# Limiting how many indirect gathers the GpSimd queue keeps in flight, in the feature gathers and in the edge-state gathers

A Trainium2 kernel in raw Bass, reviewed for correctness before it was run.

## The reference

~~~python
import numpy as np
import jax
import jax.numpy as jnp
def _softmax(x, axis=-1):
    return jax.nn.softmax(x, axis=axis)
def _gelu(x):
    return jax.nn.gelu(x, approximate=True)
def _silu(x):
    return jax.nn.silu(x)
def _sigmoid(x):
    return jax.nn.sigmoid(x)
def _layernorm(x, axis=-1, eps=1e-05):
    m = jnp.mean(x, axis=axis, keepdims=True)
    v = jnp.var(x, axis=axis, keepdims=True)
    return (x - m) / jnp.sqrt(v + eps)
def _scatter_add(tgt, idx, src, axis=0):
    return tgt.at[idx].add(src)
def _segment_sum(src, seg, n):
    return jax.ops.segment_sum(src, seg, n)
kernel_name = 'mk_gnn_ffn_d1_gnn_r8_6712c6'
def setup_inputs(seed: int=0):
    np.random.seed(seed)
    _w = jnp.asarray
    def _rec_inputs():
        import jax
        import jax.numpy as jnp
        _gk = jax.random.key(seed)
        x = -0.0002117 + 1 * jax.random.normal(jax.random.fold_in(_gk, 1), (12500, 256), jnp.float32)
        src = jax.random.randint(jax.random.fold_in(_gk, 2), (200000,), 0, 12500, jnp.int32)
        dst = jnp.minimum((12500 * jax.random.uniform(jax.random.fold_in(_gk, 3), (200000,)) ** 2.0).astype(jnp.int32), 99999)
        _o = jnp.argsort(dst, stable=True)
        src = src[_o]
        dst = dst[_o]
        edge_weight = jax.random.uniform(jax.random.fold_in(_gk, 12), (200000,), jnp.float32, 0.0, 1)
        return (x, src, dst, edge_weight)
    x, src, dst, edge_weight = _rec_inputs()
    def _L0_gnn_setup():
        import jax, jax.numpy as jnp
        import numpy as np
        N_NODES = 12500
        N_EDGES = 400000
        IN_FEATS = 256
        OUT_FEATS = 256
        key = jax.random.key(seed)
        k1, k2, k3, k4, k5, k6 = jax.random.split(key, 6)
        features = jax.random.normal(k1, (N_NODES, IN_FEATS), dtype=jnp.float32)
        edge_src = jax.random.randint(k2, (N_EDGES,), 0, N_NODES, dtype=jnp.int64)
        edge_dst = jnp.sort(jax.random.randint(k3, (N_EDGES,), 0, N_NODES, dtype=jnp.int64))
        edge_weight = jax.random.uniform(k4, (N_EDGES,), dtype=jnp.float32)
        bound = 1.0 / np.sqrt(IN_FEATS)
        W = jax.random.uniform(k5, (OUT_FEATS, IN_FEATS), dtype=jnp.float32, minval=-bound, maxval=bound)
        b = jax.random.uniform(k6, (OUT_FEATS,), dtype=jnp.float32, minval=-bound, maxval=bound)
        return {'features': features, 'edge_src': edge_src, 'edge_dst': edge_dst, 'edge_weight': edge_weight, 'W': W, 'b': b}
    _L0_gnn_all = _L0_gnn_setup()
    _L0_gnn_in = {k: v for k, v in _L0_gnn_all.items() if k in ('W', 'b')}
    del _L0_gnn_all
    def _L0_ffn_setup():
        import jax, jax.numpy as jnp
        import numpy as np
        B, N, D = (16, 512, 256)
        NUM_EXPERTS, TOP_K, HEADS = (4, 2, 4)
        N_EDGES = 131072
        LN_EPS = 1e-05
        def _layernorm(x, g, b):
            mu = x.mean(-1, keepdims=True)
            var = ((x - mu) ** 2).mean(-1, keepdims=True)
            return (x - mu) * jax.lax.rsqrt(var + LN_EPS) * g + b
        def _forward(x, edge_index, W_gat, att_src, att_dst, b_gat, ln_gamma, ln_beta, W1, b1, W2, b2):
            Bc, Nc, Dc = x.shape
            M = Bc * Nc
            x_flat = x.reshape(M, Dc)
            h = (x_flat @ W_gat).reshape(M, HEADS, NUM_EXPERTS)
            loops = jnp.arange(M, dtype=edge_index.dtype)
            src = jnp.concatenate([edge_index[0], loops])
            dst = jnp.concatenate([edge_index[1], loops])
            a_src = (h * att_src).sum(-1)
            a_dst = (h * att_dst).sum(-1)
            e = jax.nn.leaky_relu(a_src[src] + a_dst[dst], negative_slope=0.2)
            e_max = jax.ops.segment_max(e, dst, num_segments=M)
            ee = jnp.exp(e - e_max[dst])
            denom = jax.ops.segment_sum(ee, dst, num_segments=M)
            alpha = ee / (denom[dst] + 1e-16)
            msg = h[src] * alpha[:, :, None]
            agg = jax.ops.segment_sum(msg, dst, num_segments=M).reshape(M, HEADS * NUM_EXPERTS) + b_gat
            scores = _layernorm(agg, ln_gamma, ln_beta).reshape(M, HEADS, NUM_EXPERTS).mean(1)
            scores = scores.reshape(Bc, Nc, NUM_EXPERTS)
            topk_s, topk_i = jax.lax.top_k(scores, TOP_K)
            w = jax.nn.softmax(topk_s, axis=-1)
            out = jnp.zeros_like(x)
            for ei in range(NUM_EXPERTS):
                g = jnp.where(topk_i == ei, w, 0.0).sum(-1)
                hh = jax.nn.gelu(x @ W1[ei] + b1[ei], approximate=False)
                out = out + g[..., None] * (hh @ W2[ei] + b2[ei])
            return out
        key = jax.random.key(seed)
        ks = jax.random.split(key, 8)
        s = 0.05
        return {'x': jax.random.normal(ks[0], (B, N, D), jnp.float32), 'W_gat': jax.random.normal(ks[1], (D, HEADS * NUM_EXPERTS), jnp.float32) * s, 'att_src': jax.random.normal(ks[2], (HEADS, NUM_EXPERTS), jnp.float32) * s, 'att_dst': jax.random.normal(ks[3], (HEADS, NUM_EXPERTS), jnp.float32) * s, 'b_gat': jnp.zeros((HEADS * NUM_EXPERTS,), jnp.float32), 'ln_gamma': jnp.ones((HEADS * NUM_EXPERTS,), jnp.float32), 'ln_beta': jnp.zeros((HEADS * NUM_EXPERTS,), jnp.float32), 'W1': jax.random.normal(ks[4], (NUM_EXPERTS, D, 2 * D), jnp.float32) * s, 'b1': jnp.zeros((NUM_EXPERTS, 2 * D), jnp.float32), 'W2': jax.random.normal(ks[5], (NUM_EXPERTS, 2 * D, D), jnp.float32) * s, 'b2': jnp.zeros((NUM_EXPERTS, D), jnp.float32), 'edge_index': jax.random.randint(ks[6], (2, N_EDGES), 0, B * N, jnp.int32)}
    _L0_ffn_all = _L0_ffn_setup()
    _L0_ffn_in = {k: v for k, v in _L0_ffn_all.items() if k in ('W_gat', 'att_src', 'att_dst', 'b_gat', 'ln_gamma', 'ln_beta', 'W1', 'b1', 'W2', 'b2', 'edge_index')}
    del _L0_ffn_all
    return {'x': x, 'src': src, 'dst': dst, 'edge_weight': edge_weight, 'L0_gnn_W': _L0_gnn_in['W'], 'L0_gnn_b': _L0_gnn_in['b'], 'L0_ffn_W_gat': _L0_ffn_in['W_gat'], 'L0_ffn_att_src': _L0_ffn_in['att_src'], 'L0_ffn_att_dst': _L0_ffn_in['att_dst'], 'L0_ffn_b_gat': _L0_ffn_in['b_gat'], 'L0_ffn_ln_gamma': _L0_ffn_in['ln_gamma'], 'L0_ffn_ln_beta': _L0_ffn_in['ln_beta'], 'L0_ffn_W1': _L0_ffn_in['W1'], 'L0_ffn_b1': _L0_ffn_in['b1'], 'L0_ffn_W2': _L0_ffn_in['W2'], 'L0_ffn_b2': _L0_ffn_in['b2'], 'L0_ffn_edge_index': _L0_ffn_in['edge_index']}
def reference(x, src, dst, edge_weight, L0_gnn_W, L0_gnn_b, L0_ffn_W_gat, L0_ffn_att_src, L0_ffn_att_dst, L0_ffn_b_gat, L0_ffn_ln_gamma, L0_ffn_ln_beta, L0_ffn_W1, L0_ffn_b1, L0_ffn_W2, L0_ffn_b2, L0_ffn_edge_index):
    import jax
    import jax.numpy as jnp
    def _L0_gnn_ref(features, edge_src, edge_dst, edge_weight, W, b):
        import jax, jax.numpy as jnp
        import numpy as np
        N_NODES = 12500
        N_EDGES = 400000
        IN_FEATS = 256
        OUT_FEATS = 256
        msgs = features[edge_src] * edge_weight[:, None]
        agg = jax.ops.segment_sum(msgs, edge_dst, num_segments=N_NODES, indices_are_sorted=True)
        return jnp.einsum('ni,oi->no', agg, W) + b
    def _L0_ffn_ref(x, W_gat, att_src, att_dst, b_gat, ln_gamma, ln_beta, W1, b1, W2, b2, edge_index):
        import jax, jax.numpy as jnp
        import numpy as np
        B, N, D = (16, 512, 256)
        NUM_EXPERTS, TOP_K, HEADS = (4, 2, 4)
        N_EDGES = 131072
        LN_EPS = 1e-05
        def _layernorm(x, g, b):
            mu = x.mean(-1, keepdims=True)
            var = ((x - mu) ** 2).mean(-1, keepdims=True)
            return (x - mu) * jax.lax.rsqrt(var + LN_EPS) * g + b
        def _forward(x, edge_index, W_gat, att_src, att_dst, b_gat, ln_gamma, ln_beta, W1, b1, W2, b2):
            Bc, Nc, Dc = x.shape
            M = Bc * Nc
            x_flat = x.reshape(M, Dc)
            h = (x_flat @ W_gat).reshape(M, HEADS, NUM_EXPERTS)
            loops = jnp.arange(M, dtype=edge_index.dtype)
            src = jnp.concatenate([edge_index[0], loops])
            dst = jnp.concatenate([edge_index[1], loops])
            a_src = (h * att_src).sum(-1)
            a_dst = (h * att_dst).sum(-1)
            e = jax.nn.leaky_relu(a_src[src] + a_dst[dst], negative_slope=0.2)
            e_max = jax.ops.segment_max(e, dst, num_segments=M)
            ee = jnp.exp(e - e_max[dst])
            denom = jax.ops.segment_sum(ee, dst, num_segments=M)
            alpha = ee / (denom[dst] + 1e-16)
            msg = h[src] * alpha[:, :, None]
            agg = jax.ops.segment_sum(msg, dst, num_segments=M).reshape(M, HEADS * NUM_EXPERTS) + b_gat
            scores = _layernorm(agg, ln_gamma, ln_beta).reshape(M, HEADS, NUM_EXPERTS).mean(1)
            scores = scores.reshape(Bc, Nc, NUM_EXPERTS)
            topk_s, topk_i = jax.lax.top_k(scores, TOP_K)
            w = jax.nn.softmax(topk_s, axis=-1)
            out = jnp.zeros_like(x)
            for ei in range(NUM_EXPERTS):
                g = jnp.where(topk_i == ei, w, 0.0).sum(-1)
                hh = jax.nn.gelu(x @ W1[ei] + b1[ei], approximate=False)
                out = out + g[..., None] * (hh @ W2[ei] + b2[ei])
            return out
        return _forward(x, edge_index, W_gat, att_src, att_dst, b_gat, ln_gamma, ln_beta, W1, b1, W2, b2)
    x = x + _L0_gnn_ref(_layernorm(x, axis=-1), src, dst, edge_weight, L0_gnn_W, L0_gnn_b)
    x = x + _L0_ffn_ref(_layernorm(x, axis=-1)[None], L0_ffn_W_gat, L0_ffn_att_src, L0_ffn_att_dst, L0_ffn_b_gat, L0_ffn_ln_gamma, L0_ffn_ln_beta, L0_ffn_W1, L0_ffn_b1, L0_ffn_W2, L0_ffn_b2, L0_ffn_edge_index)[0]
    return x
_drawn_inputs = setup_inputs
def setup_inputs(seed=0):
    import zlib
    import numpy as np
    out = dict(_drawn_inputs(seed))
    spreads = {'L0_ffn_b_gat': (0.0, 0.1),
     'L0_ffn_ln_gamma': (1.0, 0.2),
     'L0_ffn_ln_beta': (0.0, 0.1),
     'L0_ffn_b1': (0.0, 0.1),
     'L0_ffn_b2': (0.0, 0.1)}
    factors = {}
    for name, (base, spread) in spreads.items():
        noise = np.random.default_rng([zlib.crc32(name.encode()), seed]).standard_normal(out[name].shape)
        drawn = base * np.exp(spread * noise) if base else spread * noise
        out[name] = jnp.asarray(drawn.astype(out[name].dtype))
    for name, factor in factors.items():
        out[name] = (out[name] * factor).astype(out[name].dtype)
    return out
~~~

## The kernel before

This version passed the check below.

Parts that the change does not touch are left out, as marked.

~~~python
from contextlib import ExitStack
import concourse.bass as bass
from concourse import mybir
F32 = mybir.dt.float32
BF16 = mybir.dt.bfloat16
I32 = mybir.dt.int32
ALU = mybir.AluOpType
ACT = mybir.ActivationFunctionType
AX_X = mybir.AxisListType.X
ds = bass.ds
P = 128
NODES = 12500
FEAT = 256
TILES = -(-NODES // P)
NPAD = TILES * P
FULL_TILES = NODES // P
LAST_ROWS = NODES - FULL_TILES * P
CH = 7
CHUNKS = TILES // CH
LN_EPS = 1e-5
EDGES = 200000
ETILES = -(-EDGES // P)
GT = 4
GROUPS = -(-ETILES // GT)
EBLOCKS = -(-ETILES // P)
ECOLS = EBLOCKS * P
STEPS = GROUPS + TILES - 1
RING = 16
PRE_DONE = 9
HALVES = FEAT // P
GEDGES = 131072
GCOLS = GEDGES // P
KEY_SHIFT = 14
KEY_TOP = 1 << 28
HCOLS = 16
HPIECES = GCOLS // HCOLS
STRIP = 4
HEADS, EXPERTS = 4, 4
HID = 2 * FEAT
HE = HEADS * EXPERTS
FB = HID // P
PAIRS = TILES // 2
N2 = 2 * P
EARLY_PAIRS = 43
TERMS = [0, 88, TILES]
SPREAD_BEFORE = 22
BLOCK = 128
BLOCKS = GCOLS // BLOCK
SPREAD_PAIR = 7
BLOCK_PAIR = [11, 15, 21, 27, 33, 37]
ROWF = HE + HEADS
STATE = HE + 2 * HEADS
BIG = 1.5e38
SLOPE = 0.2
class Shared:
    pass
class Count:
    def __init__(self, eng, sem, start=0):
        self.eng, self.sem, self.n = eng, sem, start
    def inc(self, ins):
        self.n += 1
        return ins.then_inc(self.sem, 1)
    def done(self, ins):
        self.inc(ins)
        self.eng.wait_ge(self.sem, self.n)
def build(nc, x, src, dst, edge_weight, W, b, W_gat, att_src, att_dst, b_gat, gamma, beta,
          W1, b1, W2, b2, edge_index, out):
    m = Shared()
    def dram(name, shape):
        return nc.dram_tensor(name, shape, F32).ap()
    feats = dram("feats", (NPAD, FEAT))
    m.x1_dram = dram("x1_dram", (NPAD, FEAT))
    m.y_dram = dram("y_dram", (NPAD, EXPERTS, FEAT))
    m.row_dram = dram("row_dram", (NPAD, ROWF))
    m.adst_dram = dram("adst_dram", (NPAD, HEADS))
    m.adst_first = dram("adst_first", (GEDGES, HEADS))
    m.state_dram = dram("state_dram", (GEDGES, STATE))
    with ExitStack() as top:
        def sem(name):
            return top.enter_context(nc.semaphore(name))
        def keep(name, shape, dt=F32):
            return top.enter_context(nc.sbuf_tensor(name, shape, dt))
        m.ident = keep("ident", [P, P])
        m.ones = keep("ones", [P, P])
        m.iota = keep("iota", [P, P])
        m.eps = keep("eps", [P, 1])
        m.src_sorted = keep("src_sorted", [P, GCOLS], I32)
        m.seg_keep = keep("seg_keep", [P, GCOLS])
        m.dst_first = keep("dst_first", [P, 1], I32)
        m.first_end = keep("first_end", [P, 1], I32)
        m.link = keep("link", [P, 2])
        m.first_pos = keep("first_pos", [P, TILES], I32)
        m.last_pos = keep("last_pos", [P, TILES], I32)
        m.has_edges = keep("has_edges", [P, TILES])
        m.node_row = keep("node_row", [P, TILES, ROWF])
        m.node_dst = keep("node_dst", [P, TILES, HEADS])
        m.mean = keep("mean", [P, TILES])
        m.rstd = keep("rstd_all", [P, TILES])
        m.shift = keep("shift", [P, TILES])
        m.w1 = keep("w1", [P, HALVES, EXPERTS, HID])
        m.w2 = keep("w2", [P, FB, EXPERTS, FEAT])
        m.b1c = keep("b1c", [P, EXPERTS, FB])
        m.b2r = keep("b2r", [P, EXPERTS, FEAT])
        m.s_load = [sem(f"tile_loaded{k}") for k in range(10)]
        m.s_store = [sem(f"tile_stored{k}") for k in range(10)]
        with ExitStack() as part1:
            def sb(name, shape, dt=F32):
                return part1.enter_context(nc.sbuf_tensor(name, shape, dt))
            m.dst_t = sb("dst_t", [P, ECOLS])
            m.src_t = sb("src_t", [P, ECOLS], I32)
            m.ew_t = sb("ew_t", [P, ECOLS])
            m.step_group = sb("step_group", [P, STEPS], I32)
            m.step_tile = sb("step_tile", [P, STEPS], I32)
            m.step_code = sb("step_code", [P, STEPS], I32)
            m.step_base = sb("step_base", [P, STEPS])
            m.group_end = sb("group_end", [P, GROUPS], I32)
            m.rows = sb("rows", [P, RING, GT, FEAT])
            m.g_stats = sb("g_stats", [P, RING, GT, 6])
            m.g_mv = sb("g_mv", [P, RING, GT, 2])
            m.g_shift = sb("g_shift", [P, RING, GT])
            m.s_got = [sem(f"rows_gathered{k}") for k in range(RING)]
            m.s_gst, m.s_gvar, m.s_gstd = sem("a_group_stats"), sem("a_group_var"), sem("a_group_std")
            m.s_grcp, m.s_gscale, m.s_gn = sem("a_group_reciprocal"), sem("a_group_scale"), sem("a_group_normed")
# ... lines 124 to 127 left out
def group_statistics(v, m, g):
    v.wait_ge(m.s_got[g], 16 * GT)
    for j in range(GT):
        q = v.bn_stats(m.g_stats[:, g, j, :], m.rows[:, g, j, :])
    q.then_inc(m.s_gst, 1)
    v.wait_ge(m.s_gst, g + 1)
    for j in range(GT):
        q = v.bn_aggr(m.g_mv[:, g, j, :], m.g_stats[:, g, j, :])
    q.then_inc(m.s_gvar, 1)
# ... lines 137 to 145 left out
def group_normalise(act, m, g):
    act.wait_ge(m.s_gscale, g + 1)
    for j in range(GT):
        q = act.activation(m.rows[:, g, j, :], m.rows[:, g, j, :], ACT.Identity,
                           scale=m.g_mv[:, g, j, 1:2], bias=m.g_shift[:, g, j:j + 1])
    q.then_inc(m.s_gn, 1)
def layernorm_and_plan(nc, sem, x, src, dst, ew, feats, m):
    with ExitStack() as ctx:
        def sb(name, shape, dt):
            return ctx.enter_context(nc.sbuf_tensor(name, shape, dt))
        XB = 8
        LENT = 2
# ... lines 158 to 165 left out
        shift = sb("a_shift", [P, XB, CH], F32)
        raw_i = m.rows[:].rearrange("p r t f -> p (r t f)")[:, (RING - 4) * GT * FEAT:(RING - 4) * GT * FEAT + 2 * ECOLS
                                                            ].bitcast(I32).rearrange("p (a b e) -> p a b e", a=2, e=P)
        spent = sb("raw", [P, 3 * ECOLS], F32)
# ... lines 170 to 180 left out
        turn = ctx.enter_context(nc.psum_tensor("turn", [P, 2, 2048], F32))
# ... lines 182 to 197 left out
        END = CHUNKS - 1
# ... lines 199 to 239 left out
        def _(pool):
# ... lines 241 to 258 left out
            pool.wait_ge(s_ev, 1)
            for g in range(RING):
                if g == RING - 4:
                    pool.wait_ge(s_ev, 2)
                for j in range(GT):
                    pool.indirect_dma_start(m.rows[:, g, j, :], None, x,
                                            bass.IndirectOffsetOnAxis(ap=m.src_t[:, g * GT + j:g * GT + j + 1], axis=0)
                                            ).then_inc(m.s_got[g], 16)
        @block.scalar
        def _(act):
# ... lines 269 to 382 left out
        def _(pe):
# ... lines 384 to 393 left out
            pe.wait_ge(s_ev, 2)
            pe.matmul(turn[:, 1, 0:GROUPS], last_sel[:], m.dst_t[:, GT - 1:GROUPS * GT:GT],
                      start=True, stop=True).then_inc(s_t, 1)
            pe.wait_ge(s_ev, 4)
# ... lines 398 to 405 left out
def weighted_sums(nc, sem, feats, edge_index, x, W, b, W_gat, att_src, att_dst, W1, b1, W2, b2, m):
    XS = 4
    with ExitStack() as ctx:
        def sb(name, shape, dt=F32):
            return ctx.enter_context(nc.sbuf_tensor(name, shape, dt))
        def pb(name, cols=512):
            return ctx.enter_context(nc.psum_tensor(name, [P, cols], F32))
        rows = m.rows
        rel = sb("rel", [P, XS, GT])
        hot = sb("hot", [P, XS, GT, P])
        key = [m.seg_keep[:], m.src_sorted[:].bitcast(F32), sb("key", [P, GCOLS])[:]]
        key_i = [m.seg_keep[:].bitcast(I32), m.src_sorted[:], key[2].bitcast(I32)]
# ... lines 418 to 453 left out
        s_ready = sem("b_rows_ready")
        s_got = m.s_got
        s_past = sem("b_past")
        s_rel, s_hot, s_mm = sem("b_rel"), sem("b_hot_ready"), sem("b_step_multiplied")
# ... lines 458 to 469 left out
        block = ctx.enter_context(nc.Block())
        full_rounds = GROUPS // RING
        left = GROUPS - full_rounds * RING
        QUADS = STEPS // XS
        PIECES, UNITS = 24, 33
        COUNTED = 16
        PER = HPIECES // COUNTED
        CUT = [1 + (QUADS - 1) * n // UNITS for n in range(UNITS + 1)]
        assert STEPS % XS == 0 and TILES % 2 == 0 and RING & (RING - 1) == 0
        turned_keys, cur = [], 2
        for k in range(1, 18):
            if k >= 11:
                turned_keys.append(cur)
                cur = 1 if cur != 1 else 0
                for _ in range(k - 10):
                    cur = 1 - cur
                turned_keys.append(cur)
                cur = 1 - cur
                for _ in range(10):
                    cur = 1 - cur
            else:
                for _ in range(k):
                    cur = 1 if cur == 2 else 1 - cur
        PC = 13
        @block.sync
        def _(sp):
            sp.dma_start(key_i[0], edge_index[1, :].rearrange("(p j) -> p j", p=P)).then_inc(s_ei, 16)
            sp.dma_start(key_i[1], edge_index[0, :].rearrange("(p j) -> p j", p=P)).then_inc(s_ei, 16)
            sp.dma_start(w_raw[:], W.rearrange("(o p) i -> p o i", p=P)).then_inc(s_w, 16)
            sp.dma_start(wg[:], W_gat.rearrange("(k p) c -> p k c", p=P)).then_inc(s_w, 16)
            sp.dma_start(brow[:], b.rearrange("(a n) -> a n", a=1)).then_inc(s_w, 16)
            for n, a in enumerate((att_src, att_dst)):
                sp.dma_start(att[:, n, :], a.rearrange("(o h) e -> o (h e)", o=1).to_broadcast([P, HE])
                             ).then_inc(s_w, 16)
            for k in range(HALVES):
                sp.dma_start(m.w1[:, k, :, :], W1[:, k * P:(k + 1) * P, :].rearrange("e p n -> p e n")
                             ).then_inc(s_experts, 16)
            for k in range(FB):
                sp.dma_start(m.w2[:, k, :, :], W2[:, k * P:(k + 1) * P, :].rearrange("e p n -> p e n")
                             ).then_inc(s_experts, 16)
            for e in range(EXPERTS):
                sp.dma_start(m.b2r[:, e, :], b2[e:e + 1, :].to_broadcast([P, FEAT])).then_inc(s_experts, 16)
            with nc.allow_non_contiguous_dma(reason="a bias of 8 KB, once"):
                for e in range(EXPERTS):
                    sp.dma_start(m.b1c[:, e, :], b1[e, :].rearrange("(k p) -> p k", p=P)).then_inc(s_experts, 16)
            sp.wait_ge(s_pc, PC)
            flat = m.adst_first.rearrange("(q p n) c -> q p (n c)", q=8, p=P)
            for q in range(8):
                sp.dma_start(flat[q], zeros[:]).then_inc(s_zo, 16)
            for g in range(RING):
                sp.wait_ge(m.s_gn, g + 1)
                sp.sem_inc(s_ready, 1)
            with sp.Fori(1, full_rounds) as i:
                for k in range(RING):
                    sp.wait_ge(s_got[k], i * (16 * GT) + 16 * GT)
                    sp.sem_inc(s_ready, 1)
            for k in range(left):
                sp.wait_ge(s_got[k], (full_rounds + 1) * 16 * GT)
                sp.sem_inc(s_ready, 1)
            sp.wait_ge(s_experts, 16 * (HALVES + FB + 2 * EXPERTS))
            sp.wait_ge(s_zo, 16 * 8)
            for q in range(len(TERMS) - 1):
                for n, (d, t) in enumerate(((m.row_dram, m.node_row), (m.adst_dram, m.node_dst))):
                    sp.wait_ge(s_row, 2 * q + n + 1)
                    sp.dma_start(d.rearrange("(p t) c -> p t c", p=P)[:, TERMS[q]:TERMS[q + 1], :],
                                 t[:, TERMS[q]:TERMS[q + 1], :]).then_inc(s_fin, 16)
            sp.wait_ge(s_fin, 16 * 2 * (len(TERMS) - 1))
        @block.gpsimd
        def _(pool):
            def gather(g):
                for j in range(GT):
                    pool.indirect_dma_start(rows[:, g % RING, j, :], None, feats,
                                            bass.IndirectOffsetOnAxis(ap=m.src_t[:, g * GT + j:g * GT + j + 1], axis=0)
                                            ).then_inc(s_got[g % RING], 16)
            def refill(g):
                end = pool.value_load(m.group_end[0:1, g - RING:g - RING + 1], min_val=1, max_val=STEPS)
                pool.wait_ge(s_mm, end)
                pool.sem_inc(s_past, 1)
                gather(g)
            c = Count(pool, s_pc)
            c.inc(pool.memset(zero_b[:], 0.0))
            c.inc(pool.memset(shift_dn[:], 0.0))
            c.inc(pool.iota(sign[:, 1:2], pattern=[[0, 1]], base=0, channel_multiplier=1,
                            allow_small_or_imprecise_dtypes=True))
            c.inc(pool.iota(iota_b[:], pattern=[[1, P]], base=0, channel_multiplier=0,
                            allow_small_or_imprecise_dtypes=True))
            c.inc(pool.memset(before[:], 1.0))
            c.inc(pool.memset(zeros[:], 0.0))
            pool.wait_ge(s_pc, c.n)
            for t in (sums, sums_t, xc, xc_t, xs[:, 2:XS, :]):
                c.inc(pool.memset(t[:], 0.0))
            c.inc(pool.affine_select(out=shift_dn[:], in_=shift_dn[:], compare_op=ALU.not_equal, fill=1.0,
                                     base=1, pattern=[[-1, P]], channel_multiplier=1))
            c.inc(pool.affine_select(out=before[:], in_=before[:], compare_op=ALU.is_gt, fill=0.0, base=0,
                                     pattern=[[1, P]], channel_multiplier=-1))
            assert c.n == PC
            for g in range(RING, GROUPS):
                refill(g)
            pool.wait_ge(s_pos, 1)
            pool.wait_ge(s_zo, 16 * 8)
            pool.wait_ge(s_row, 2)
            for t in range(SPREAD_BEFORE):
                spread(pool, m, t)
        @block.scalar
        def _(act):
            def load(d, slot):
                if isinstance(d, int) and d == TILES - 1:
                    act.dma_start(xs[0:LAST_ROWS, slot, :], x[FULL_TILES * P:NODES, :]).then_inc(s_xin, 16)
                else:
                    act.dma_start(xs[:, slot, :], x[0:FULL_TILES * P, :].rearrange("(t p) f -> t p f", p=P)[
                        ds(d, 1), :, :].rearrange("t p f -> p (t f)")).then_inc(s_xin, 16)
            def tile(j, r):
                real = isinstance(j, int)
                par = r % 2
                act.wait_ge(s_tile, j + 1)
                if not real or j < TILES:
                    t = act.copy(sums[:], psA[:, par * 512:par * 512 + FEAT])
                if not real or 1 <= j < TILES + 1:
                    t = act.copy(sums_t[:], psS[:, 0:FEAT])
                if not real or 2 <= j < TILES + 2:
                    n = j - 2
                    if not real or n >= 2:
                        act.wait_ge(s_x1o[par], j * 8 - (16 + 8 * par))
                        act.sem_inc(s_past, 1)
                    act.activation(x1[:, par, :], psX[:, 0:FEAT], ACT.Copy, accum_out=m.mean[:, ds(n, 1)]
                                   ).then_inc(s_a, 1)
                    act.wait_ge(s_a, j * 2 - 3)
                    act.sem_inc(s_past, 1)
                    act.mul(m.mean[:, ds(n, 1)], m.mean[:, ds(n, 1)], -1.0 / FEAT).then_inc(s_a, 1)
                    act.dma_start(m.x1_dram.rearrange("(t p) f -> t p f", p=P)[ds(n, 1), :, :].rearrange(
                        "t p f -> p (t f)"), x1[:, par, :]).then_inc(s_x1o[par], 16)
                    act.wait_ge(s_a, j * 2 - 2)
                    act.sem_inc(s_past, 1)
                    act.activation(xc[:], psX[:, 0:FEAT], ACT.Identity, bias=m.mean[:, ds(n, 1)])
                    t = act.activation(squares[:], psX[:, 0:FEAT], ACT.Square, bias=m.mean[:, ds(n, 1)],
                                       accum_out=m.rstd[:, ds(n, 1)])
                if not real or 3 <= j < TILES + 3:
                    t = act.copy(xc_t[:], psY[:, 0:FEAT])
                if not real or 4 <= j < TILES + 4:
                    t = act.copy(m.node_row[:, ds(j - 4, 1), 0:HE], psH[:, 0:HE])
                t.then_inc(s_evac, 1)
                if not real or j + 2 <= TILES:
                    act.wait_ge(s_xin, j * 16 + 32)
                if not real or j + 2 < TILES:
                    load(j + 2, (r + 2) % XS)
            act.sem_inc(s_evac, 1)
# ... lines 616 to 620 left out
            act.copy(w_t[:], psX[:, :].rearrange("p (k o) -> p k o", k=HALVES)).then_inc(s_wte, 1)
            for g in range(PRE_DONE, RING):
                group_deviation(act, m, g)
            for g in range(PRE_DONE, RING):
                group_normalise(act, m, g)
            for j in range(XS):
                tile(j, j)
            LOOPED = (TILES - 3) // XS
# ... lines 629 to 645 left out
        def _(pe):
# ... lines 647 to 675 left out
            def step(s, r):
                code = pe.value_load(m.step_code[0:1, ds(s, 1)], min_val=0, max_val=GROUPS * 4 - 1)
                pe.wait_ge(s_hot, s + 1)
                pe.wait_ge(s_ready, (code >> 2) + 1)
                for j in range(GT):
                    t = pe.matmul(psA[:, ds(((code >> 1) & 1) * 512, FEAT)], hot[:, r, j, :],
                                  rows[:, ds((code >> 2) & (RING - 1), 1), j, :], start=False, stop=False)
                t.then_inc(s_mm, 1)
                with pe.If((code & 1) == 1):
# ... lines 685 to 725 left out
        def _(v):
            c = Count(v, s_s)
            def one_hots(s, r, first=False):
                g = v.value_load(m.step_group[0:1, ds(s, 1)], min_val=0, max_val=GROUPS - 1)
                if not first:
                    v.wait_ge(s_mm, s - (XS - 1))
                v.tensor_scalar(rel[:, r, :], m.dst_t[:, ds(g * GT, GT)], m.step_base[:, ds(s, 1)], None,
                                ALU.subtract).then_inc(s_rel, 1)
                v.wait_ge(s_rel, s + 1)
                for j in range(GT):
                    t = v.tensor_scalar(hot[:, r, j, :], m.iota[:], rel[:, r, j:j + 1],
                                        m.ew_t[:, ds(g * GT + j, 1)], ALU.is_equal, ALU.mult)
                t.then_inc(s_hot, 1)
            def sort_init():
# ... lines 740 to 869 left out
            for r in range(XS):
                one_hots(r, r, first=True)
            for g in range(PRE_DONE, RING):
                group_statistics(v, m, g)
            for g in range(PRE_DONE, RING):
                group_scale(v, m, g)
            sort_init()
# ... lines 877 to 893 left out
def late_experts(nc, sem, ctx, m, name, first, pairs):
    def sb(what, shape):
        return ctx.enter_context(nc.sbuf_tensor(f"{name}_{what}", shape, F32))
    def pb(what, shape):
        return ctx.enter_context(nc.psum_tensor(f"{name}_{what}", shape, F32))
# ... lines 899 to 1044 left out
def attention_and_experts(nc, sem, m):
    with ExitStack() as ctx:
        def sb(name, shape, dt=F32):
            return ctx.enter_context(nc.sbuf_tensor(name, shape, dt))
        NBUF = 3
# ... lines 1050 to 1054 left out
        yo = sb("yo", [P, EXPERTS, 2, FEAT])
        got = sb("got", [P, NBUF, BLOCK, STATE])
        adst = sb("adst", [P, GCOLS, HEADS])
        adfirst = sb("adfirst", [P, HEADS])
        logit = sb("logit", [P, HEADS, BLOCK])
        decay = sb("decay", [P, HEADS, BLOCK])
        limit = sb("limit", [P, BLOCK])
        mx = sb("mx", [P, HEADS, BLOCK + 1])
        last = sb("last_state", [P, ROWF])
        whole = sb("whole", [P, 1])
        tail = sb("tail", [P, 2, ROWF])
        tail_t = sb("tail_t", [ROWF, 2, P])
        carried = sb("carried", [ROWF, P + 1])
        cin = sb("cin", [P, 2, ROWF])
        out_max = sb("out_max", [P, HEADS])
        factor = sb("factor", [P, 2, HEADS])
        in_max = sb("in_max", [P, HEADS])
        row = sb("first_row", [P, STATE])
        row_max = sb("row_max", [P, HEADS])
        row_factor = sb("row_factor", [P, 2, HEADS])
        psL = [ctx.enter_context(nc.psum_tensor(f"d_hidden{n}", [P, 2, N2], F32)) for n in range(4)]
        psO = [ctx.enter_context(nc.psum_tensor(f"d_expert{n}", [P, 2, FEAT], F32)) for n in range(2)]
        psY = ctx.enter_context(nc.psum_tensor("d_y_turned", [P, HALVES, N2], F32))
        psE = ctx.enter_context(nc.psum_tensor("e_turn", [P, 512], F32))
        psT, psB = psE[:, 0:2 * P], psE[:, 2 * P:3 * P]
        s_x = [sem("d_x0"), sem("d_x1")]
        s_yn, s_ty, s_yt = sem("d_normed"), sem("d_y_turned"), sem("d_yt_ready")
        s_l1, s_hid, s_l2, s_yo = sem("d_l1"), sem("d_hidden_ready"), sem("d_l2"), sem("d_out_ready")
        s_st = [sem(f"d_stored{e}") for e in range(EXPERTS)]
        s_got = [sem(f"d_gathered{k}") for k in range(NBUF)]
        s_kept = [sem(f"d_states_stored{k}") for k in range(NBUF)]
        s_ad, s_af = sem("d_adst"), sem("d_adst_first")
        s_v, s_a, s_go, s_fin = sem("d_softmax_vector"), sem("d_softmax_scalar"), sem("d_ask_act"), sem("d_states_ready")
        s_t, s_ask = sem("d_tail_turned"), sem("d_ask_pe")
        s_row, s_merged, s_put = sem("d_first_row"), sem("d_first_row_merged"), sem("d_first_row_stored")
        by_head = lambda a: a.rearrange("p j h -> p h j")
        by_expert = lambda a: a.rearrange("p (h x) -> p h x", x=EXPERTS)
        head = [ch // EXPERTS if ch < HE else ch - HE for ch in range(ROWF)]
        state_rows = m.state_dram.rearrange("(p j) c -> p j c", p=P)
        special = {SPREAD_PAIR} | set(BLOCK_PAIR) | {i + 1 for i in BLOCK_PAIR}
        def pairs_in_order(eng, pair):
            i = 1
            while i < EARLY_PAIRS:
                n = i
                while n + 1 < EARLY_PAIRS - 2 and n not in special and n + 1 not in special:
                    n += 2
                if n > i:
                    with eng.Fori(i // 2, n // 2) as u:
                        for k in range(2):
                            pair(u * 2 + (k + 1), (k + 1) % 2)
                    i = n
                else:
                    for k in range(2):
                        pair(i + k, (i + k) % 2)
                    i += 2
        block = ctx.enter_context(nc.Block())
        @block.sync
        def _(sp):
            sp.wait_ge(m.s_sc, 16 * TILES)
            sp.dma_start(adst[:], m.adst_first.rearrange("(p j) h -> p j h", p=P)).then_inc(s_ad, 16)
            for b in range(BLOCKS):
                sp.wait_ge(s_fin, b + 1)
                sp.dma_start(state_rows[:, b * BLOCK:(b + 1) * BLOCK, :], got[:, b % NBUF, :, :]
                             ).then_inc(s_kept[b % NBUF], 16)
        @block.gpsimd
        def _(pool):
            for t in range(SPREAD_BEFORE, TILES):
                spread(pool, m, t)
            pool.indirect_dma_start(adfirst[:], None, m.adst_dram,
                                    bass.IndirectOffsetOnAxis(ap=m.dst_first[:], axis=0)).then_inc(s_af, 16)
            for b in range(BLOCKS):
                k = b % NBUF
                if b >= NBUF:
                    pool.wait_ge(s_kept[k], b // NBUF * 16)
                for j in range(BLOCK):
                    pool.indirect_dma_start(got[:, k, j, 0:ROWF], None, m.row_dram,
                                            bass.IndirectOffsetOnAxis(
                                                ap=m.src_sorted[:, b * BLOCK + j:b * BLOCK + j + 1], axis=0)
                                            ).then_inc(s_got[k], 16)
            for k in range(NBUF):
                pool.wait_ge(s_kept[k], 16 * len(range(k, BLOCKS, NBUF)))
            pool.indirect_dma_start(row[:], None, m.state_dram,
                                    bass.IndirectOffsetOnAxis(ap=m.first_end[:], axis=0)).then_inc(s_row, 16)
            pool.wait_ge(s_merged, 1)
            pool.indirect_dma_start(m.state_dram, bass.IndirectOffsetOnAxis(ap=m.first_end[:], axis=0),
                                    row[:], None).then_inc(s_put, 16)
            pool.wait_ge(s_put, 16)
        @block.scalar
        def _(act):
            def load(i, k):
                act.dma_start(xd[:, k, :, :], m.x1_dram.rearrange("(t p) f -> p t f", p=P)[:, ds(i * 2, 2), :]
                              ).then_inc(s_x[k], 16)
            def hidden(n, e, first=False):
                for q in range(2):
                    act.wait_ge(s_l1, n * 2 + (q + 1))
                    if q == 0 and not first:
                        act.wait_ge(s_l2, n - 1)
                    for f in range(2):
                        t = act.activation(hid[:, e % 2, 2 * q + f, :], psL[(e % 2) * 2 + q][:, f, :], ACT.Gelu,
                                           bias=b1c[:, e, 2 * q + f:2 * q + f + 1])
                    t.then_inc(s_hid, 1)
            def store(n, e, i):
                act.wait_ge(s_yo, n + 1)
                act.dma_start(m.y_dram.rearrange("(t p) e f -> p t e f", p=P)[:, ds(i * 2, 2), e, :], yo[:, e, :, :]
                              ).then_inc(s_st[e], 16)
            def exponentials(b):
                rows = got[:, b % NBUF, :, :]
                act.wait_ge(s_go, b + 1)
                act.activation(decay[:], decay[:], ACT.Exp).then_inc(s_a, 1)
                act.activation(by_head(rows[:, :, HE:ROWF]), logit[:], ACT.Exp).then_inc(s_a, 1)
                act.copy(by_head(rows[:, :, ROWF:STATE]), mx[:, :, 1:BLOCK + 1]).then_inc(s_a, 1)
            def pair(i, k, first=False):
                fixed = isinstance(i, int)
                for e in range(EXPERTS):
                    hidden(i * EXPERTS + e, e, first=first and e < 2)
                    if e == 0 and not (fixed and i >= EARLY_PAIRS - 2):
                        load(i + 2, k)
                    if e >= 1:
                        store(i * EXPERTS + (e - 1), e - 1, i)
                    elif not first:
                        store(i * EXPERTS - 1, EXPERTS - 1, i - 1)
                if fixed and i in BLOCK_PAIR:
                    exponentials(BLOCK_PAIR.index(i))
            load(0, 0)
            load(1, 1)
            pair(0, 0, first=True)
            pairs_in_order(act, pair)
            store(EARLY_PAIRS * EXPERTS - 1, EXPERTS - 1, EARLY_PAIRS - 1)
            for b in range(len(BLOCK_PAIR), BLOCKS):
                exponentials(b)
            act.wait_ge(s_go, BLOCKS + 1)
            act.activation(factor[:], factor[:], ACT.Exp).then_inc(s_a, 1)
            act.wait_ge(s_go, BLOCKS + 2)
            act.activation(row_factor[:], row_factor[:], ACT.Exp).then_inc(s_a, 1)
            for e in range(EXPERTS):
                act.wait_ge(s_st[e], 16 * EARLY_PAIRS)
        @block.tensor
        def _(pe):
            def layer1(i, k, n, e, first=False):
                if e == 0:
                    pe.wait_ge(s_yt, i + 1)
                for q in range(2):
                    if not first:
                        pe.wait_ge(s_hid, n * 2 + (q - 3))
                    for f in range(2):
                        for h in range(HALVES):
# ... lines 1201 to 1248 left out
        def _(v):
# ... lines 1250 to 1277 left out
            def maxima(b):
                rows = got[:, b % NBUF, :, :]
                j = slice(b * BLOCK, (b + 1) * BLOCK)
                v.wait_ge(s_got[b % NBUF], 16 * BLOCK * (b // NBUF + 1))
                c.done(v.tensor_scalar(limit[:], m.seg_keep[:, j], 2 * BIG, -BIG, ALU.mult, ALU.add))
                c.done(v.tensor_tensor(logit[:], by_head(rows[:, :, HE:ROWF]), by_head(adst[:, j, :]), ALU.add))
                c.done(v.scalar_tensor_tensor(logit[:], logit[:], SLOPE, logit[:], ALU.mult, ALU.max))
                for h in range(HEADS):
                    c.done(v.tensor_tensor_scan(mx[:, h, 1:BLOCK + 1], limit[:], logit[:, h, :], mx[:, h, 0:1],
                                                ALU.min, ALU.max))
                c.done(v.tensor_tensor(decay[:], mx[:, :, 0:BLOCK], mx[:, :, 1:BLOCK + 1], ALU.subtract))
                c.done(v.tensor_tensor(logit[:], logit[:], mx[:, :, 1:BLOCK + 1], ALU.subtract))
                c.done(v.tensor_scalar(decay[:], decay[:], 0.0, None, ALU.min))
                v.sem_inc(s_go, 1)
            def messages(b):
                rows = got[:, b % NBUF, :, :]
                keep = m.seg_keep[:, b * BLOCK:(b + 1) * BLOCK]
                v.wait_ge(s_a, 3 * b + 3)
                c.done(v.tensor_copy(mx[:, :, 0], mx[:, :, BLOCK]))
                c.done(v.tensor_tensor(decay[:], decay[:], keep[:, None, :].to_broadcast([P, HEADS, BLOCK]), ALU.mult))
                for a in range(0, BLOCK, 32):
                    msg = rows[:, a:a + 32, 0:HE].rearrange("p j (h x) -> p j h x", x=EXPERTS)
                    c.done(v.tensor_tensor(msg, msg, rows[:, a:a + 32, HE:ROWF][:, :, :, None].to_broadcast(
                        [P, 32, HEADS, EXPERTS]), ALU.mult))
            def sums(b, start, stop):
                rows = got[:, b % NBUF, :, :]
                for ch in range(start, stop):
                    c.done(v.tensor_tensor_scan(rows[:, :, ch], decay[:, head[ch], :], rows[:, :, ch],
                                                last[:, ch:ch + 1], ALU.mult, ALU.add))
            def block_end(b):
                c.done(v.tensor_copy(last[:], got[:, b % NBUF, BLOCK - 1, 0:ROWF]))
                v.sem_inc(s_fin, 1)
            def slot(i, e):
# ... lines 1311 to 1391 left out
def combine(nc, sem, b_gat, gamma, beta, out, m):
    with ExitStack() as ctx:
        def sb(name, shape, dt=F32):
            return ctx.enter_context(nc.sbuf_tensor(name, shape, dt))
        T = TILES
        SLOTS = 10
        ROUNDS = PAIRS // SLOTS
        REST = PAIRS - ROUNDS * SLOTS
        PART = [0, 2 * SLOTS, 4 * SLOTS, T]
        PARTS = len(PART) - 1
# ... lines 1402 to 1416 left out
        LATE = EARLY_PAIRS
        lane = late_experts(nc, sem, ctx, m, "last", LATE, PAIRS - LATE)
        assert LATE >= PAIRS - REST
        s_c, s_clear = sem("f_const"), sem("f_states_cleared")
        s_got = [sem(f"f_gathered{n}") for n in range(PARTS)]
        s_v, s_go, s_a = sem("f_vector"), sem("f_ask_act"), sem("f_act")
        s_in, s_out, in0, out0 = m.s_load, m.s_store, m.loads, m.stores
# ... lines 1424 to 1429 left out
        def _(sp):
# ... lines 1431 to 1458 left out
            for k in range(SLOTS):
                if k == SLOTS // 2:
                    sp.wait_ge(s_got[0], 16 * PART[1])
                load(0, k)
            round_(0)
# ... lines 1464 to 1470 left out
        def _(pool):
            pool.memset(ns[:], 0.0).then_inc(s_clear, 1)
            pool.wait_ge(s_clear, 1)
            for part in range(PARTS):
                for t in range(PART[part], PART[part + 1]):
                    pool.indirect_dma_start(ns[:, t, :], None, m.state_dram,
                                            bass.IndirectOffsetOnAxis(ap=m.last_pos[:, t:t + 1], axis=0),
                                            bounds_check=GEDGES - 1, oob_is_err=False).then_inc(s_got[part], 16)
        @block.scalar
        def _(act):
# ... lines 1481 to 1507 left out
        def _(v):
# ... lines 1509 to 1513 left out
            def gates(part):
# ... lines 1515 to 1519 left out
                has4 = m.has_edges[:, a:b, None].to_broadcast(n4)
                v.wait_ge(s_got[part], 16 * (b - a))
                c.done(v.tensor_tensor(mxm[:, a:b, :], ns[:, a:b, ROWF:STATE], has4, ALU.mult))
                c.done(v.tensor_tensor(mxm[:, a:b, :], mxm[:, a:b, :], one[:, 0, a:b][:, :, None].to_broadcast([P, b - a, HEADS]), ALU.add))
# ... lines 1524 to 1583 left out
            LINKS = 2 * EXPERTS - 1
# ... lines 1585 to 1595 left out
_INS = ["x", "src", "dst", "edge_weight", "L0_gnn_W", "L0_gnn_b", "L0_ffn_W_gat", "L0_ffn_att_src",
        "L0_ffn_att_dst", "L0_ffn_b_gat", "L0_ffn_ln_gamma", "L0_ffn_ln_beta", "L0_ffn_W1", "L0_ffn_b1",
        "L0_ffn_W2", "L0_ffn_b2", "L0_ffn_edge_index"]
def kernel(**inputs):
# ... lines 1600 to 1605 left out
    for name in _INS:
        a = _np.ascontiguousarray(inputs[name])
        arrays[f"in_{name}"] = a
        args.append(nc.dram_tensor(f"in_{name}", a.shape, _mybir.dt.from_np(a.dtype), kind="ExternalInput").ap())
    out = nc.dram_tensor("out_0", (NODES, FEAT), F32, kind="ExternalOutput").ap()
# ... lines 1611 to 1614 left out
~~~

## The change

The change bounds the number of outstanding indirect DMAs on the GpSimd queue. When the feature ring is refilled, group `g` is gathered only once group `g - GROUPS_UNDER_WAY` has arrived. In the attention phase, each single-column gather waits for the gather `UNDER_WAY` positions earlier. Both limits reuse the completion semaphores that the consumers already wait on, so no new semaphore or buffer is needed.

~~~diff
--- before.py
+++ after.py
@@ -47,8 +47,10 @@
 BLOCK = 128
 BLOCKS = GCOLS // BLOCK
 SPREAD_PAIR = 7
 BLOCK_PAIR = [11, 15, 21, 27, 33, 37]
+UNDER_WAY = 4
+GROUPS_UNDER_WAY = 3
 ROWF = HE + HEADS
 STATE = HE + 2 * HEADS
 BIG = 1.5e38
 SLOPE = 0.2
@@ -541,8 +543,10 @@
                     pool.indirect_dma_start(rows[:, g % RING, j, :], None, feats,
                                             bass.IndirectOffsetOnAxis(ap=m.src_t[:, g * GT + j:g * GT + j + 1], axis=0)
                                             ).then_inc(s_got[g % RING], 16)
             def refill(g):
+                far = g - GROUPS_UNDER_WAY
+                pool.wait_ge(s_got[far % RING], 16 * GT * (far // RING + 1))
                 end = pool.value_load(m.group_end[0:1, g - RING:g - RING + 1], min_val=1, max_val=STEPS)
                 pool.wait_ge(s_mm, end)
                 pool.sem_inc(s_past, 1)
                 gather(g)
@@ -1126,8 +1130,11 @@
                 k = b % NBUF
                 if b >= NBUF:
                     pool.wait_ge(s_kept[k], b // NBUF * 16)
                 for j in range(BLOCK):
+                    far = b * BLOCK + j - UNDER_WAY
+                    if far >= 0:
+                        pool.wait_ge(s_got[far // BLOCK % NBUF], 16 * (far // BLOCK // NBUF * BLOCK + far % BLOCK + 1))
                     pool.indirect_dma_start(got[:, k, j, 0:ROWF], None, m.row_dram,
                                             bass.IndirectOffsetOnAxis(
                                                 ap=m.src_sorted[:, b * BLOCK + j:b * BLOCK + j + 1], axis=0)
                                             ).then_inc(s_got[k], 16)
~~~

## The check

The check is the build for the chip, then a run in the instruction-level simulator with its race detector on. The run must end, and the outputs must be finite and agree with the reference within bounds. The ways it can end:

A. it passes
B. a data race: two accesses to the same memory (SBUF, PSUM or DRAM) that nothing orders, a PSUM bank conflict among them
C. a semaphore race: a wait that different increments can meet, or an increment or clear that is not ordered with a wait and can change what the wait sees
D. deadlock or hang: instructions wait on each other for ever, whether the build finds the cycle, the simulator stops, or the run times out
E. NaN or inf turns up in an output or on the way
F. wrong values: finite, but they differ from the reference by more than the check allows
G. a read of memory that was never written or still holds another tile's data, or an access out of bounds
H. the build refuses the kernel: no space, an operand or instruction that the hardware rules do not allow, or a check of the builder such as low-precision accumulation
I. the chip stops the program with an error

## The review, before the run

The change adds only waits on GpSimd. No buffer, shape, operand or numeric step changes, so the questions are wait values, progress, and whether each wait has one meaning.

**Refill, counts.** Every group puts `GT` = 4 gathers on `s_got[g % RING]`, which is 64 per group. The first 16 groups are issued in `layernorm_and_plan` on the same semaphores. After group `far`, its slot stands at `64 * (far // 16 + 1)`, exactly the awaited value. For g = 16, far = 13 and the wait is `s_got[13] >= 64`. For g = 32, far = 29 and the wait is `s_got[13] >= 128`.

**Refill, ambiguity.** The next gather on far's slot is group far + 16 = g + 13, not yet issued. All increments issued on that semaphore are therefore needed to meet the wait. The three groups in flight sit on three different semaphores. Safe.

**Refill, progress.** The awaited gathers are already issued and depend on nothing later. The `s_mm` wait on the runtime value `end`, and sync's `s_ready` relay, are unchanged. No cycle.

**Attention gathers, indices.** GCOLS is 1024, so BLOCKS = 8 with three buffers. Take `far = b * BLOCK + j - 4`. At b = 1, j = 0, far = 124, which gives `s_got[0] >= 16 * 125`. At j = 3 it is `16 * 128`, the full block. At b = 3, j = 4, far = 384, which gives `s_got[0] >= 16 * 129`. The arithmetic names the intended gather, and no value is unreachable.

**Attention gathers, ambiguity.** This place deserves the least trust. All 128 gathers of a block increment one semaphore through `.then_inc(s_got[k], 16)`. At b = 0, j = 4 the new line waits for `s_got[0] >= 16`. Gathers 0, 1, 2 and 3 are already issued on `s_got[0]`, and nothing orders their completions. Together they can bring it to 64.

Any one of the four can supply the 16, or partial increments from several can. At j = 5 the wait is for 32 while gathers 1 to 4 may be outstanding. The pattern repeats through each block. Only far = last column of a block awaits everything issued on its semaphore.

The Trainium skill's page "DMA: Bandwidth & Descriptors" warns of this: when DMAs in flight share a semaphore, a wait for 16·(k+1) may pass before DMA k has landed, because a later DMA's engines fill the count. It also says that one queue does not order completions.

The wait is only a throttle, so the data survives the ambiguity: `maxima` still waits for `16 * BLOCK * (b // NBUF + 1)`, the full total. A detector that checks semaphores can nevertheless report a wait whose satisfying increments are not determined.

The visible older DMA waits avoid the shape. `s_xin` waits for all issued loads before issuing the next, `s_x1o` alternates by parity, `s_kept` and `s_st` are per slot, and the `s_got` consumers wait for whole groups or blocks. The old kernel passing therefore does not vouch for this wait.

**Buffer reuse.** `got[:, k]` is still guarded by `s_kept[k]`, and the `rows` ring by `s_mm`. Extra waits remove no ordering. Safe.

**Deadlock.** Each new wait concerns earlier gathers from the same engine, with reachable counts. Safe.

**Values, NaN, uninitialised reads.** Gather sources, destinations and consumer waits are unchanged. Safe.

**Build.** Static `wait_ge` calls before a `value_load` or an indirect DMA match existing usage. Safe.

The remaining route to a pass is that the simulator treats gathers on one GpSimd queue as completing in order, so that 16·(n+1) means gather n.

A 0.21, B 0.03, C 0.70, D 0.02, E 0.005, F 0.01, G 0.01, H 0.01, I 0.005

Forecast: C

## The result

The version failed with a semaphore race.

~~~text
SemaphoreRace: Pool (I-37965) waits for semaphore $200 d_gathered0 >= 16, which can be met by Pool (I-37953) (incremented it to 16) and also by Pool (I-37962) (incremented it to 64): on hardware the wait may pass after either.
~~~

## The repair

A later version passed the same check. Against the failing version:

~~~diff
--- before.py
+++ after.py
@@ -1079,19 +1079,19 @@
         psL = [ctx.enter_context(nc.psum_tensor(f"d_hidden{n}", [P, 2, N2], F32)) for n in range(4)]
         psO = [ctx.enter_context(nc.psum_tensor(f"d_expert{n}", [P, 2, FEAT], F32)) for n in range(2)]
         psY = ctx.enter_context(nc.psum_tensor("d_y_turned", [P, HALVES, N2], F32))
         psE = ctx.enter_context(nc.psum_tensor("e_turn", [P, 512], F32))
         psT, psB = psE[:, 0:2 * P], psE[:, 2 * P:3 * P]
         s_x = [sem("d_x0"), sem("d_x1")]
         s_yn, s_ty, s_yt = sem("d_normed"), sem("d_y_turned"), sem("d_yt_ready")
         s_l1, s_hid, s_l2, s_yo = sem("d_l1"), sem("d_hidden_ready"), sem("d_l2"), sem("d_out_ready")
         s_st = [sem(f"d_stored{e}") for e in range(EXPERTS)]
-        s_got = [sem(f"d_gathered{k}") for k in range(NBUF)]
+        s_got = [sem(f"d_gathered{k}") for k in range(UNDER_WAY)]
         s_kept = [sem(f"d_states_stored{k}") for k in range(NBUF)]
         s_ad, s_af = sem("d_adst"), sem("d_adst_first")
         s_v, s_a, s_go, s_fin = sem("d_softmax_vector"), sem("d_softmax_scalar"), sem("d_ask_act"), sem("d_states_ready")
         s_t, s_ask = sem("d_tail_turned"), sem("d_ask_pe")
         s_row, s_merged, s_put = sem("d_first_row"), sem("d_first_row_merged"), sem("d_first_row_stored")
         by_head = lambda a: a.rearrange("p j h -> p h j")
         by_expert = lambda a: a.rearrange("p (h x) -> p h x", x=EXPERTS)
         head = [ch // EXPERTS if ch < HE else ch - HE for ch in range(ROWF)]
         state_rows = m.state_dram.rearrange("(p j) c -> p j c", p=P)
@@ -1125,25 +1125,25 @@
             for t in range(SPREAD_BEFORE, TILES):
                 spread(pool, m, t)
             pool.indirect_dma_start(adfirst[:], None, m.adst_dram,
                                     bass.IndirectOffsetOnAxis(ap=m.dst_first[:], axis=0)).then_inc(s_af, 16)
             for b in range(BLOCKS):
                 k = b % NBUF
                 if b >= NBUF:
                     pool.wait_ge(s_kept[k], b // NBUF * 16)
                 for j in range(BLOCK):
-                    far = b * BLOCK + j - UNDER_WAY
-                    if far >= 0:
-                        pool.wait_ge(s_got[far // BLOCK % NBUF], 16 * (far // BLOCK // NBUF * BLOCK + far % BLOCK + 1))
+                    n = b * BLOCK + j
+                    if n >= UNDER_WAY:
+                        pool.wait_ge(s_got[n % UNDER_WAY], 16 * (n // UNDER_WAY))
                     pool.indirect_dma_start(got[:, k, j, 0:ROWF], None, m.row_dram,
                                             bass.IndirectOffsetOnAxis(
                                                 ap=m.src_sorted[:, b * BLOCK + j:b * BLOCK + j + 1], axis=0)
-                                            ).then_inc(s_got[k], 16)
+                                            ).then_inc(s_got[n % UNDER_WAY], 16)
             for k in range(NBUF):
                 pool.wait_ge(s_kept[k], 16 * len(range(k, BLOCKS, NBUF)))
             pool.indirect_dma_start(row[:], None, m.state_dram,
                                     bass.IndirectOffsetOnAxis(ap=m.first_end[:], axis=0)).then_inc(s_row, 16)
             pool.wait_ge(s_merged, 1)
             pool.indirect_dma_start(m.state_dram, bass.IndirectOffsetOnAxis(ap=m.first_end[:], axis=0),
                                     row[:], None).then_inc(s_put, 16)
             pool.wait_ge(s_put, 16)
         @block.scalar
@@ -1279,19 +1279,20 @@
                     c.inc(v.memset(m.seg_keep[:, 0:1], 0.0))
                     c.inc(v.memset(mx[:, :, 0:1], -BIG))
                     c.inc(v.memset(last[:], 0.0))
                     c.inc(v.tensor_copy(adst[:, 0, :], adfirst[:]))
                     c.done(v.tensor_tensor(whole[:], m.link[:, 0:1], m.link[:, 1:2], ALU.mult))
                 c.done(v.tensor_tensor_scan(adst[:, :, n], m.seg_keep[:], adst[:, :, n], 0.0, ALU.mult, ALU.add))
             def maxima(b):
                 rows = got[:, b % NBUF, :, :]
                 j = slice(b * BLOCK, (b + 1) * BLOCK)
-                v.wait_ge(s_got[b % NBUF], 16 * BLOCK * (b // NBUF + 1))
+                for q in range(UNDER_WAY):
+                    v.wait_ge(s_got[q], 16 * (BLOCK // UNDER_WAY) * (b + 1))
                 c.done(v.tensor_scalar(limit[:], m.seg_keep[:, j], 2 * BIG, -BIG, ALU.mult, ALU.add))
                 c.done(v.tensor_tensor(logit[:], by_head(rows[:, :, HE:ROWF]), by_head(adst[:, j, :]), ALU.add))
                 c.done(v.scalar_tensor_tensor(logit[:], logit[:], SLOPE, logit[:], ALU.mult, ALU.max))
                 for h in range(HEADS):
                     c.done(v.tensor_tensor_scan(mx[:, h, 1:BLOCK + 1], limit[:], logit[:, h, :], mx[:, h, 0:1],
                                                 ALU.min, ALU.max))
                 c.done(v.tensor_tensor(decay[:], mx[:, :, 0:BLOCK], mx[:, :, 1:BLOCK + 1], ALU.subtract))
                 c.done(v.tensor_tensor(logit[:], logit[:], mx[:, :, 1:BLOCK + 1], ALU.subtract))
                 c.done(v.tensor_scalar(decay[:], decay[:], 0.0, None, ALU.min))
~~~

## Which parts matter

Each of these was run through the same check:

- only the part of the repair at lines 1088 to 1088 (from `s_got = [sem(f"d_gathered{k}") for k in range(NBUF)]`) of the failing version: failed with a semaphore race, as before
- only the part of the repair at lines 1134 to 1136 (from `far = b * BLOCK + j - UNDER_WAY`) of the failing version: was refused by the build ("IndexError: list index out of range /   line 1618, in kernel: build(nc, *args, out) /   line 128, in build: attention_and_experts(nc, sem, m)")
- only the part of the repair at lines 1288 to 1288 (from `v.wait_ge(s_got[b % NBUF], 16 * BLOCK * (b // NBUF + 1))`) of the failing version: was refused by the build ("IndexError: list index out of range /   line 1112, in pairs_in_order: pair(i + k, (i + k) % 2) /   line 1344, in pair: slot(i, e)")
- the repair without its part at lines 1088 to 1088 (from `s_got = [sem(f"d_gathered{k}") for k in range(NBUF)]`) of the failing version: was refused by the build ("IndexError: list index out of range /   line 1619, in kernel: build(nc, *args, out) /   line 128, in build: attention_and_experts(nc, sem, m)")
- the repair without its part at lines 1140 to 1140 (from `).then_inc(s_got[k], 16)`) of the failing version: failed with a semaphore race, as before
- the repair without its part at lines 1288 to 1288 (from `v.wait_ge(s_got[b % NBUF], 16 * BLOCK * (b // NBUF + 1))`) of the failing version: deadlocked ("DeadlockException: Deadlock detected! / simulate(): machine quiescent with 15 timeline(s) still parked — deadlock: /   core 0 I-37703: parked on SemWait { wait: SyncWait { sync_type: semaphore, id: 212, ant_name: Some("d_states_ready"), wait_mode: sem_ge_imm, wait_value: Some(1), wait_reg: None }, receive_overhead_ns: 0 }")

## Why

**The fault.** The new wait in the edge-state gathers asks a shared semaphore which one of several gathers has finished. These lines of the failing version cause it together:

- `s_got = [sem(f"d_gathered{k}") for k in range(NBUF)]`, one semaphore per buffer;
- `).then_inc(s_got[k], 16)`, which puts all 128 gathers of a block on that semaphore;
- `pool.wait_ge(s_got[far // BLOCK % NBUF], 16 * (far // BLOCK // NBUF * BLOCK + far % BLOCK + 1))`, which asks for a partial sum.

**How the message arises.** On `d_gathered0` the awaited value is 16 only when `far` is 0, so at b = 0, j = 4. By then gathers j = 0 to 3 have been issued on `d_gathered0`, and no wait orders their completions.

Together they can raise it to 64. The tool names the increment to 16 and the increment to 64 as both able to meet `>= 16`. I-37953 and I-37962 fit the first and fourth gather.

The same shape recurs later in a block. At j = 5 the value is 32 while 80 has been issued. The run stopped at the first case.

**What cures it.** The repair uses `UNDER_WAY` = 4 semaphores. Gather n increments `s_got[n % UNDER_WAY]` after waiting for `16 * (n // UNDER_WAY)` on that same semaphore.

At n = 4 the wait is `s_got[0] >= 16`, and only gather 0 has been issued there. From then on each semaphore has at most one gather in flight, so each value has one source. This is a cure: the limit of four now means what it says.

`maxima` must follow. Each semaphore now receives 128 / 4 = 32 gathers per block, so the consumer waits for `16 * (BLOCK // UNDER_WAY) * (b + 1)` on all four.

**What the partial runs show.**

- The new semaphore list alone still races, because the waits and increments are the old ones.
- The new wait alone, or the new consumer wait alone, indexes a fourth semaphore that does not exist. The repair without the longer list fails the same way.
- The repair without the changed increment still races: four gathers again add to one semaphore before n = 4.
- The repair without the changed consumer wait deadlocks. In code order, Pool issues blocks 0 to 2, then at b = 3 waits on `s_kept[0]` before gathering. By then `s_got[0]` can reach 3 × 512 = 1536, but the old `maxima(0)` waits for 2048. Sync waits at `sp.wait_ge(s_fin, b + 1)` for block 0, the parked `d_states_ready` of the message. So Pool waits for sync's store, sync for Vector's `block_end`, and Vector for gathers that Pool has not issued.

So the longer list, the changed increment and the changed consumer wait are each needed. The repair without the new wait was not run.

**What is unrelated.** The wait added in `refill` is not touched by the repair, and the repaired version passed with it. It asks for the whole of what has been issued on its slot, 64 per group.

**Not settled.** The evidence does not show why the limit was wanted, or whether four gathers is a needed bound on a chip; the version before, without this limit, passed the check. The Vector calls that order `maxima` are left out.

## On a chip

The wait would be loose on a chip too: the Trainium skill's "DMA: Bandwidth & Descriptors" says DMAs in flight that share a semaphore can fill each other's counts, so the limit would bound outstanding increments rather than gathers. By the code, the data should survive, since `maxima` waits for the full `16 * BLOCK * (b // NBUF + 1)`. Whether exceeding four gathers in flight would do harm is shown nowhere.

## The review in hindsight

The review was right, and the tool's message matches the trip it worked out. The deciding step was to count what had been issued on the semaphore at each wait, not only what the wait asks for: "Gathers 0, 1, 2 and 3 are already issued on `s_got[0]`, and nothing orders their completions. Together they can bring it to 64."

The same count separated the two halves of the change. In `refill` the awaited value equals everything issued on the slot, so that wait was cleared, and the repaired version kept it unchanged.

The review also refused to take the earlier version's pass as evidence for the new wait, because the old consumers waited for whole groups or blocks.

## What to carry to other kernels

When a wait is added to limit DMAs in flight, compare its value with everything already issued on that semaphore; if less is asked than was issued and no wait orders those completions, several of them can meet it. When the limit reuses a consumer's semaphore, check whether it asks for a full total or a partial one: here the partial one raced. Give each in-flight slot its own semaphore, as the Trainium skill's "DMA: Bandwidth & Descriptors" advises, and change the increments and every consumer's count with it: here, leaving the consumer wait out deadlocked.
